# A change to a kernel

A Trainium2 kernel in raw Bass. Each change is traced through the code before it is run; then its result is given, and at the end why.

## The inputs

The reference program's inputs, by name, type and shape:

~~~text
x: float32 [6250, 256]
src: int32 [100000]
dst: int32 [100000]
edge_attr_4: float32 [100000, 4]
edge_attr_8: float32 [100000, 8]
node_vec1: float32 [6250, 1]
L0_gnn_W_gc: float32 [256, 256]
L0_gnn_b_gc: float32 [256]
L0_gnn_W_res: float32 [256, 256]
L0_gnn_b_res: float32 [256]
L0_gnn_Wg: float32 [256, 64]
L0_gnn_bg: float32 [64]
L0_gnn_w1: float32 [64, 256, 512]
L0_gnn_b1: float32 [64, 512]
L0_gnn_w2: float32 [64, 512, 256]
L0_gnn_b2: float32 [64, 256]
L0_gnn_gamma: float32 [256]
L0_gnn_beta: float32 [256]
L1_gnn_w_neigh: float32 [256, 256]
L1_gnn_w_self: float32 [256, 256]
L1_gnn_b_self: float32 [256]
L2_gnn_W_conv: float32 [256, 128]
L2_gnn_b_conv: float32 [128]
L2_gnn_W_lin: float32 [128, 256]
L2_gnn_b_lin: float32 [256]
L3_gnn_sc_w0: float32 [64, 64]
L3_gnn_sc_w1: float32 [64, 64]
L3_gnn_lin1_w0: float32 [64, 64]
L3_gnn_lin1_w1: float32 [64, 64]
L3_gnn_fc_w1: float32 [8, 64]
L3_gnn_fc_w2: float32 [64, 256]
L3_gnn_lin2_w00: float32 [64, 64]
L3_gnn_lin2_w01: float32 [64, 64]
L3_gnn_lin2_w10: float32 [64, 64]
L3_gnn_lin2_w11: float32 [64, 64]
~~~

## The kernel

This version passes the check below. Parts that the changes do not touch are left out, as marked.

~~~python
from contextlib import ExitStack
import numpy as np
import concourse.bass as bass
from concourse import mybir
F32 = mybir.dt.float32
I32 = mybir.dt.int32
U32 = mybir.dt.uint32
BF16 = mybir.dt.bfloat16
ALU = mybir.AluOpType
ACT = mybir.ActivationFunctionType
AX_X = mybir.AxisListType.X
ds = bass.ds
N = 6250
E = 100000
D = 256
P = 125
T = N // P
Q = 128
# ... lines 19 to 27 left out
X_EXP = 64
# ... lines 29 to 32 left out
MUL = 64
# ... lines 34 to 38 left out
    def __init__(self, eng, sem, base=0):
        self.eng, self.sem, self.base, self.n = eng, sem, base, 0
# ... lines 41 to 44 left out
def for_tiles(eng, count, body, ahead=(), ring=2, turns=False):
    def call(f, t, b, turn):
        f(t, b, turn if turns else is_zero(turn))
    def step(t, b, turn, last_b):
        for lead, f in ahead:
            if last_b is None or last_b + lead < ring:
                call(f, t + lead, (b + lead) % ring, turn + (b + lead) // ring)
        call(body, t, b, turn)
    for lead in sorted({k for k, _ in ahead}, reverse=True):
        for k, f in ahead:
            if k == lead:
                for t in range(k):
                    call(f, t, t % ring, 0)
    for t in range(ring):
        step(t, t, 0, None)
    if count > 2 * ring:
        with eng.Fori(1, count // ring - 1) as i:
            for b in range(ring):
# ... lines 63 to 68 stand in the diff
        skip_runtime_bounds_check_because="the table of windows is clamped to these bounds where it is written")[1]
def is_zero(turn):
    return isinstance(turn, int) and turn == 0
def carry_wait(eng, sem):
    eng.sem_inc(sem, 1)
def dram(nc, name, shape, dt=F32):
    return nc.dram_tensor(name, shape, dt, kind="Internal").ap()
def bc(ap, axis, shape):
    return ap.unsqueeze(axis).broadcast_to(shape)
class Net:
    def __init__(self, nc, ctx, a):
        self.nc, self.a = nc, a
        def sb(name, shape, dt=F32):
            return ctx.enter_context(nc.sbuf_tensor(name, shape, dt))
        self.x = sb("x_res", [P, T, D])
        self.acc_full = sb("acc", [Q, T * 2 * D])
        self.acc = self.acc_full[0:P, :]
# ... lines 86 to 99 left out
        self.ones = sb("ones", [Q, Q])
# ... lines 101 to 103 left out
        self.ra = sb("ra", [P, T])
        self.rb = sb("rb", [P, T])
        self.root_out = sb("root_out", [P, T])
        self.root_in = sb("root_in", [P, T])
        self.root_loop = sb("root_loop", [P, T])
        self.mean_in = sb("mean_in", [P, T])
        self.rc = sb("rc", [P, T])
        self.rstd = sb("rstd", [P, T])
        self.nmr = sb("nmr", [P, T])
        self.eps = sb("eps", [Q, 1])
        self.bank = [ctx.enter_context(nc.psum_tensor(f"bank{i}", [Q, 512], F32)) for i in range(8)]
# ... lines 115 to 119 left out
class Phase:
    def __init__(self, net, name):
        self.net, self.nc, self.name = net, net.nc, name
# ... lines 123 to 131 left out
    def sb(self, name, shape, dt=F32):
        return self.ctx.enter_context(self.nc.sbuf_tensor(f"{self.name}_{name}", shape, dt))
    def sem(self, name):
        sem = self.nc.alloc_semaphore(f"{self.name}_{name}")
        self.net.used.append(sem)
        return sem
# ... lines 138 to 163 left out
def prepare(net, buf):
    a = net.a
    COLS = 8
    with net.phase("prep") as ph:
# ... lines 168 to 181 left out
        CLEAR = 18
        zero, s_clear = ph.sb("zero", [Q, CLEAR * D]), ph.sem("clear")
# ... lines 184 to 186 left out
        below, count = net.below, ph.sb("count", [P, T])
# ... lines 188 to 195 left out
        s_const, s_x, s_ids = ph.sem("const"), ph.sem("x"), [ph.sem("src"), ph.sem("dst")]
# ... lines 197 to 199 left out
        s_past, s_sum, s_copies, s_zero = ph.sem("past"), ph.sem("sum"), ph.sem("copies"), ph.sem("zero")
# ... lines 201 to 337 left out
def group_edges(net):
# ... lines 339 to 348 left out
    with net.phase("group") as ph:
        count, offset, junk = ph.sb("count", [P, T]), ph.sb("offset", [P, T]), ph.sb("junk", [P, T])
        to = [ph.sb(f"to{b}", [P, 1], I32) for b in (0, 1)]
        rec = [(ph.sb(f"ids{b}", [P, 2], I32), ph.sb(f"attr{b}", [P, 4]), ph.sb(f"scal{b}", [P, 8])) for b in (0, 1)]
        rows = [ph.sb(f"rows{b}", [P, 8]) for b in (0, 1)]
        cols = [ph.sb(f"cols{b}", [8, P]) for b in (0, 1)]
        s_step, s_count, s_offset, s_place = ph.sem("step"), ph.sem("count"), ph.sem("offset"), ph.sem("place")
        s_rec, s_to, s_sent = [ph.sem("rec0"), ph.sem("rec1")], ph.sem("to"), [ph.sem("sent0"), ph.sem("sent1")]
        s_idle, s_grouped, s_rows = ph.sem("idle"), ph.sem("grouped"), [ph.sem("rows0"), ph.sem("rows1")]
        s_turned, s_flat, s_stored = ph.sem("turned"), ph.sem("flat"), [ph.sem("stored0"), ph.sem("stored1")]
        def unordered(eng):
            return eng.If(eng.value_load(net.flag[0:1, 0:1], min_val=0, max_val=E) > 0)
        with ph.block() as block:
            @block.vector
            def _(dve):
                with unordered(dve):
# ... lines 365 to 380 left out
                    def stage(t, b, first):
                        if not first:
                            dve.wait_ge(s_sent[b], (t - b) * 24)
                        dve.tensor_copy(to[b][:, :], place[:, ds(t, 1)]).then_inc(s_to, 1)
                    for_tiles(dve, EC, stage)
                    def copy(t, b, first):
                        dve.wait_ge(s_turned, t + 1)
                        if not first:
                            dve.wait_ge(s_stored[b], (t - b) * 8)
                        dve.tensor_copy(cols[b][:, :], net.bank[b][0:8, 0:P]).then_inc(s_flat, 1)
                    for_tiles(dve, EC, copy)
            @block.tensor
            def _(pe):
                with unordered(pe):
                    pe.wait_ge(s_count, 1)
                    pe.matmul(net.bank[0][0:P, 0:T], net.tri[0:P, 0:P], count[:, :], start=True, stop=False,
                              skip_group_check=True)
                    pe.matmul(net.bank[0][0:P, 1:T], net.ones[0:P, 0:P], net.below[:, 0:T - 1], start=False, stop=True,
                              skip_group_check=True).then_inc(s_offset, 1)
                    def turn(t, b, first):
                        pe.wait_ge(s_rows[b], (t - b) * 8 + 16)
                        if not first:
                            pe.wait_ge(s_flat, t - 1)
                        pe.transpose(net.bank[b][0:8, 0:P], rows[b][:, :], net.ident[0:P, 0:P]).then_inc(s_turned, 1)
                    for_tiles(pe, EC, turn)
            @block.sync
            def _(sp):
                with unordered(sp):
                    def load(t, b, first):
# ... lines 410 to 436 left out
            def _(act):
                with unordered(act):
                    def store(t, b, first):
                        act.wait_ge(s_flat, t + 1)
                        act.dma_start(net.scal_t[:, ds(P * t, P)], cols[b][:, :]).then_inc(s_stored[b], 16)
                    for_tiles(act, EC, store)
                    for b in (0, 1):
                        act.wait_ge(s_stored[b], 8 * EC)
def load_windows(net):
    with net.phase("windows") as ph:
# ... lines 447 to 449 left out
        s_got, s_flat, s_turned = ph.sem("got"), ph.sem("flat"), ph.sem("turned")
        of_src, of_dst = net.bank[0:2], net.bank[2:4]
        with ph.block() as block:
# ... lines 453 to 459 left out
            def _(dve):
# ... lines 461 to 465 left out
                dve.wait_ge(s_turned, 2 * GROUPS_W)
# ... lines 467 to 471 left out
            def _(pe):
                for g in range(GROUPS_W):
                    pe.wait_ge(s_flat, 2 * g + 2)
                    k, c = divmod(g, GROUPS_W // 2)
                    for of, to in ((src[g], of_src[k]), (dst[g], of_dst[k])):
                        pe.transpose(to[:, WG * c:WG * (c + 1)], of[:, :], net.ident[0:WG, 0:WG]).then_inc(s_turned, 1)
def node_row(view, t):
    return view[:, ds(t, 1), :].rearrange("p a d -> p (a d)")
STORE = 5
HOT_W = 126
def tiles_of(table, first):
    return table[ds(P * first, P * STORE), :].rearrange("(t p) d -> p t d", p=P)
def aggregate(net, tag, table, degrees=False, split=False, root=None, shift=None):
    sums = D + 1 if degrees else D
    acc = net.acc_view(D)
    GROUPS = 4
    PER = WPI // GROUPS
    AHEAD = 12
    HOTS, HOT_AHEAD = 8, 6
    BANKS = 4
    with net.phase(tag) as ph:
        msg = [ph.sb(f"msg{r}", [Q, sums]) for r in range(WPI)]
        hot = [ph.sb(f"hot{r}", [Q, HOT_W]) for r in range(HOTS)]
        idx = [ph.sb(f"idx{g}", [Q, PER], I32) for g in range(GROUPS)]
# ... lines 496 to 508 stand in the diff
            shift_cols = ph.sb("shift_cols", [Q, P])
        loads = 1 + len(root[1]) if root else 3 if shift else 0
        if split:
            whole = ph.sb("whole", [Q, SPLIT])
            parts = [ph.sb(f"part{k}", [Q, SPLIT], BF16) for k in range(3)]
            s_whole, s_parts, s_split = ph.sem("whole"), ph.sem("parts"), ph.sem("split")
            flat_in = net.scal_t.rearrange("k n -> (k n)").rearrange("(p c) -> p c", p=Q)
            flat_out = [net.scal_parts[k].rearrange("k n -> (k n)").rearrange("(p c) -> p c", p=Q) for k in range(3)]
# ... lines 517 to 519 left out
        with ph.block() as block:
            @block.gpsimd
            def _(pool):
                if degrees:
                    for r in range(WPI):
                        pool.memset(msg[r][:, D:sums], 1.0).then_inc(s_ones, 1)
                def body(i, tile, last):
                    for g in range(GROUPS):
                        pool.wait_ge(s_idx, GROUPS * i + g + 1)
                        carry_wait(pool, s_idle)
                        for r in range(PER):
                            pool.indirect_dma_start(
                                out=msg[PER * g + r][:, 0:D], out_offset=None, in_=table[:, :],
# ... lines 533 to 536 left out
            def _(dve):
                def stage(i, r):
                    if r % PER == 0:
                        dve.wait_ge(s_sum, WPI * i + r + PER)
                        dve.tensor_copy(idx[r // PER][:, :].bitcast(F32),
                                        net.src_w[:, ds(WPI * i + r, PER)].bitcast(F32)).then_inc(s_idx, 1)
# ... lines 543 to 545 left out
                def add(i, w, tile):
                    dve.wait_ge(s_sum, WPI * i + w + 1 + WPI)
                    dve.wait_ge(s_add, WPI * i + w + BANKS)
                    row, bank = node_row(acc, tile), net.bank[w % BANKS]
                    if degrees:
                        count = net.deg_in[:, ds(tile, 1)]
                        dve.tensor_tensor(count, count, bank[0:P, D:D + 1], ALU.add)
                    dve.tensor_tensor(row, row, bank[0:P, 0:D], ALU.add).then_inc(s_add, 1)
# ... lines 554 to 564 left out
                def body(i, tile, last):
                    tiles = load_values(dve, net.win_tab[0:1, ds(WPI * i, WPI)], T - 1)
                    for w in range(WPI):
# ... lines 568 to 578 left out
                        if w == 11 and tile and root and to_x:
                            dve.wait_ge(s_root, i + 1)
                            row = node_row(net.x, i)
                            dve.tensor_tensor(row, row, side[0:P, 0:D], ALU.add).then_inc(s_rooted, 1)
                        if w == 11 and tile and shift:
                            row = node_row(net.x, i)
# ... lines 585 to 589 left out
                dve.sem_inc(s_add, BANKS)
                if degrees:
                    dve.memset(net.deg_in[:, :], 0.0).then_inc(s_const, 1)
                    dve.wait_ge(s_const, 1)
                if shift:
                    dve.wait_ge(s_ones, 16 * loads)
                    dve.tensor_scalar(shift_cols[:, :], net.ones[:, 0:P], shift_c[:, :], None, ALU.mult).then_inc(s_const, 1)
                    dve.wait_ge(s_root, 1)
                iterations(dve, body)
            @block.tensor
            def _(pe):
                pe.sem_inc(s_sum, WPI)
                if degrees:
                    pe.wait_ge(s_ones, WPI + 16 * loads)
                else:
                    pe.wait_ge(s_ones, 16 * loads)
                if shift:
                    pe.wait_ge(s_const, 1)
                    pe.matmul(side[0:P, 0:D], shift_cols[:, :], shift_w[:, :], start=True, stop=False)
                    pe.matmul(side[0:P, 0:D], net.ones[0:1, 0:P], shift_b[:, :], start=False, stop=True).then_inc(s_root, 1)
                def body(i, tile, last):
                    for w in range(WPI):
                        pe.wait_ge(s_hot, WPI * i + w + 1)
                        pe.wait_ge(s_add, WPI * i + w + 1)
                        pe.wait_ge(s_msg[w], 16 * i + 16)
# ... lines 615 to 640 stand in the diff
                            act.dma_start(flat_out[k][:, ds(SPLIT * i, SPLIT)], parts[k][:, :]).then_inc(s_parts, 16)
                if root or split:
                    iterations(act, body)
                if split:
                    act.wait_ge(s_parts, 48 * STEPS + 48)
            @block.sync
            def _(sp):
                if root:
                    sp.dma_start(root_w[:, :, :], in_chunks(weights)).then_inc(s_ones, 16)
                    for k, b in enumerate(biases):
                        sp.dma_start(root_b[k:k + 1, :], b.unsqueeze(0)).then_inc(s_ones, 16)
                if shift:
                    sp.dma_start(shift_c[:, :], conv_b.unsqueeze(1)).then_inc(s_ones, 16)
                    sp.dma_start(shift_w[:, :], lin_w).then_inc(s_ones, 16)
                    sp.dma_start(shift_b[:, :], lin_b.unsqueeze(0)).then_inc(s_ones, 16)
                if split:
                    sp.sem_inc(s_split, 5)
                    sp.sem_inc(s_parts, 48)
                    with sp.Fori(0, STEPS) as i:
                        sp.wait_ge(s_split, 5 * i + 5)
                        sp.dma_start(whole[:, :], flat_in[:, ds(SPLIT * i, SPLIT)]).then_inc(s_whole, 16)
def node_cols(net, t):
    return net.acc_full[:, T * D:2 * T * D].rearrange("p (t d) -> p t d", d=D)[:, ds(t, 1), 0:2 * P].rearrange(
# ... lines 664 to 798 stand in the diff
        cols = [ph.sb(f"cols{b}", [Q, chunks, P]) for b in (0, 1)]
        turned, product = net.bank[0:2], net.bank[2:4]
        s_w, s_staged, s_turned, s_copied = ph.sem("w"), ph.sem("staged"), ph.sem("turned"), ph.sem("copied")
        s_product, s_finished, s_step = ph.sem("product"), ph.sem("finished"), ph.sem("step")
        s_stored, s_before = [ph.sem("stored0"), ph.sem("stored1")], ph.sem("before")
        loads = load(None, ph, None)
        with ph.block() as block:
            @block.sync
            def _(sp):
                load(sp, ph, s_w)
                if store:
                    def body(g, b, first):
                        sp.wait_ge(s_finished, STORE * g + STORE)
                        sp.dma_start(tiles_of(store[0], STORE * g), store[1][b][:, :, :]).then_inc(s_stored[b], 16)
                    for_tiles(sp, T // STORE, body)
                    for b in (0, 1):
                        sp.wait_ge(s_stored[b], 16 * (T // STORE // 2))
            @block.scalar
            def _(act):
                def body(t, b, first):
                    if before:
                        act.wait_ge(s_before, t + 1)
                    if not first:
                        act.wait_ge(s_turned, t - 1)
                    stage(act, t, rows[b]).then_inc(s_staged, 1)
                for_tiles(act, T, body)
            @block.tensor
            def _(pe):
                def turn(t, b, first):
                    pe.wait_ge(s_staged, t + 1)
                    for c in range(chunks):
                        mm = pe.transpose(turned[b][:, c * P:(c + 1) * P], rows[b][:, c * Q:(c + 1) * Q],
                                          net.ident[0:P, 0:P])
                    mm.then_inc(s_turned, 1)
                def body(t, b, first):
                    pe.wait_ge(s_copied, t + 1)
                    if not first:
                        pe.wait_ge(s_finished, t - 1)
                    products(pe, cols[b], product[b]).then_inc(s_product, 1)
# ... lines 838 to 840 left out
            def _(dve):
                def copy(t, b, turn):
                    dve.wait_ge(s_turned, t + 1)
                    to, of = cols[b % 2][:, :, :].rearrange("p c n -> p (c n)"), turned[b % 2][:, 0:chunks * P]
                    if "bias" in net.got:
                        ins = dve.tensor_scalar(to, of, net.got["bias"][:, :], None, ALU.add)
                    else:
                        ins = dve.tensor_copy(to, of)
                    ins.then_inc(s_copied, 1)
                def body(t, b, turn):
                    dve.wait_ge(s_product, t + 1)
                    if store and b % STORE == 0 and not is_zero(turn):
                        dve.wait_ge(s_stored[b // STORE], 16 * turn)
                    step = Chain(dve, s_step, t * steps)
                    row = store[1][b // STORE][:, b % STORE, :] if store else None
                    finish(dve, step, t, row, product[b % 2]).then_inc(s_finished, 1)
                    assert step.n == steps
# ... lines 858 to 860 left out
                for_tiles(dve, T, body, ahead=((4, prior), (1, copy)) if before else ((1, copy),), ring=2 * STORE,
                          turns=True)
def loader(*items):
    def load(sp, ph, sem):
# ... lines 865 to 869 left out
        for name, _, pairs in items:
# ... lines 871 to 880 left out
def experts(net, buf, outb):
    nc, a = net.nc, net.a
    xm = net.acc_view(D)
    with ExitStack() as ctx:
        def sb(name, shape, dt=F32):
            return ctx.enter_context(nc.sbuf_tensor(f"moe_{name}", shape, dt))
# ... lines 887 to 901 left out
        def stage(act, t, rows):
            return act.activation(rows[:, :], node_row(xm, t), ACT.Copy)
        def products(pe, cols, po):
            for c in (0, 1):
                mm = pe.matmul(po[0:P, 0:X_EXP], cols[:, c, :], net.got["wg"][:, c, :], start=(c == 0), stop=(c == 1))
            return mm
# ... lines 908 to 919 left out
            before = ph.sb("before", [P, T, X_EXP])
# ... lines 921 to 927 left out
            s_rows, s_diff, s_exp, s_zero = ph.sem("rows"), ph.sem("diff"), ph.sem("exp"), ph.sem("zero")
# ... lines 929 to 1020 left out
            s_idle = ph.sem("idle")
            s_row, s_to, s_sent = ph.sem("row"), ph.sem("to"), [ph.sem("sent0"), ph.sem("sent1")]
# ... lines 1023 to 1025 left out
                    def body(t, b, first):
                        if not first:
                            act.wait_ge(s_sent[b], (t - b) * 16)
                        act.activation(row[b][:, :], node_row(xm, t), ACT.Copy).then_inc(s_row, 1)
# ... lines 1030 to 1032 left out
                    def body(t, b, first):
                        if not first:
                            dve.wait_ge(s_sent[b], (t - b) * 16)
                        dve.tensor_copy(to[b][:, :].bitcast(F32), node_row(put, t).bitcast(F32)).then_inc(s_to, 1)
# ... lines 1037 to 1051 left out
        with net.phase("ffn") as ph:
            R = RING = 6
            KD, KH = D // Q, HID // Q
# ... lines 1055 to 1060 left out
            ones = ph.sb("ones", [3, Q], BF16)
# ... lines 1062 to 1069 left out
            s_turned, s_copied, s_hidden, s_gelu = ph.sem("turned"), ph.sem("copied"), ph.sem("hidden"), ph.sem("gelu")
            s_product, s_res, s_stored = ph.sem("product"), ph.sem("res"), [ph.sem("st0"), ph.sem("st1")]
# ... lines 1072 to 1087 left out
                    def body(t, b, turn):
                        e = pool.value_load(exp_tab[0:1, ds(t, 1)], min_val=0, max_val=X_EXP - 1)
                        r = b % R
                        if not is_zero(turn):
                            pool.wait_ge(s_product, t - R + 1)
                        pool.dma_start(rows[r][:, :], buf[ds(Q * t, Q), :]).then_inc(s_in[r], 16)
                        pool.dma_start(b2[r][:, :], net.b2_parts[:, ds(e, 1), :].rearrange("k e d -> k (e d)")).then_inc(s_in[r], 16)
# ... lines 1095 to 1149 left out
                    def copy(t, b, turn):
                        dve.wait_ge(s_turned, t + 1)
                        if not (is_zero(turn) and b < 2):
                            dve.wait_ge(s_hidden, t - 1)
                        dve.tensor_copy(cols[b % 2][:, :, :].rearrange("p c n -> p (c n)"),
                                        turned[b % 2][:, 0:D]).then_inc(s_copied, 1)
                    def body(t, b, turn):
                        dve.wait_ge(s_product, t + 1)
                        if not (is_zero(turn) and b < 2):
                            dve.wait_ge(s_stored[b % 2], 8 * (t - b % 2))
                        dve.tensor_copy(res[b % 2][:, :], product[b % 2][:, 0:D]).then_inc(s_res, 1)
                    for_tiles(dve, MT, body, ahead=((2, copy),), ring=RING, turns=True)
        with net.phase("take") as ph:
            R = 5
            got = [[ph.sb(f"got{b}{k}", [P, D]) for k in (0, 1)] for b in range(R)]
            of = [ph.sb(f"of{b}", [P, 2], I32) for b in range(R)]
            s_idle = ph.sem("idle")
            s_of, s_got, s_y, s_step = ph.sem("of"), [ph.sem(f"got{b}") for b in range(R)], ph.sem("y"), ph.sem("step")
# ... lines 1168 to 1185 left out
                    def body(t, b, turn):
                        dve.wait_ge(s_got[b], 32 * turn + 32)
                        step = Chain(dve, s_step, t)
                        y = node_row(xm, t)
                        step(dve.scalar_tensor_tensor(y, got[b][0][:, :], gate[:, ds(t, 1), 0], y, ALU.mult, ALU.add))
                        dve.scalar_tensor_tensor(y, got[b][1][:, :], gate[:, ds(t, 1), 1], y,
                                                 ALU.mult, ALU.add).then_inc(s_y, 1)
# ... lines 1193 to 1195 left out
                    def body(t, b, turn):
                        pe.wait_ge(s_y, t + 1)
                        pe.matmul(net.bank[0][0:P, 0:D], net.ones[0:P, 0:P], node_row(xm, t),
                                  start=is_zero(t), stop=is_zero(t - (T - 1)))
# ... lines 1200 to 1207 left out
        mean, scale = ph.sb("mean", [P, D]), ph.sb("scale", [P, D])
        gamma, beta = ph.sb("gamma", [P, D]), ph.sb("beta", [P, D])
        s_w, s_all, s_step, s_yc, s_sq = ph.sem("w"), ph.sem("all"), ph.sem("step"), ph.sem("yc"), ph.sem("sq")
        s_var, s_root, s_beta = ph.sem("var"), ph.sem("root"), ph.sem("beta")
# ... lines 1212 to 1256 left out
def tensor_product_edges(net, table):
    a = net.a
    acc = net.acc_view(2 * D)
    R = 8
    with net.phase("tp") as ph:
# ... lines 1262 to 1274 left out
        s_idx, s_src, s_idle = ph.sem("idx"), [ph.sem(f"src{r}") for r in range(R)], ph.sem("idle")
# ... lines 1276 to 1282 left out
        with ph.block() as block:
            @block.sync
            def _(sp):
# ... lines 1286 to 1289 left out
                for k in range(3):
                    for m in range(3):
                        row = 8 * (3 * k + m)
# ... lines 1293 to 1306 left out
                def body(w, b, first):
                    if b % 2 == 0:
                        pool.wait_ge(s_idx, w + 2)
                        carry_wait(pool, s_idle)
                    pool.indirect_dma_start(
                        out=src[b][:, :], out_offset=None, in_=table[:, :],
                        in_offset=bass.IndirectOffsetOnAxis(ap=idx[b // 2][:, b % 2:b % 2 + 1], axis=0)).then_inc(s_src[b], 16)
# ... lines 1314 to 1321 left out
                def body(w, b, first):
                    act.wait_ge(s_hot, w + 1)
                    act.wait_ge(s_attr[b], 4 * (w - b) + 32)
                    if not fresh(first, b, 4):
                        act.wait_ge(s_sum, w - 3)
                    for c in range(4):
                        ins = act.activation(hots[b % 4][:, c, :], hot[b][:, :], ACT.Copy, scale=attr[b][:, c:c + 1])
                    ins.then_inc(s_hots, 1)
                for_tiles(act, WINDOWS, body, ahead=((2, hidden),), ring=R)
            @block.tensor
            def _(pe):
# ... lines 1333 to 1343 left out
                def body(w, b, first):
# ... lines 1345 to 1351 left out
                    for c in range(3):
                        mm = pe.matmul(out[:, 4 + c:8:3 - c, :], h[:, 1 + c, :], m[:, 4:6 + c:1 + c, :],
# ... lines 1354 to 1360 left out
            def _(dve):
                dve.wait_ge(s_fc, 16 * 5)
                split_parts(Chain(dve, s_fc1), dve, [part[:, :] for part in fc1_parts], fc1[:, :])
                dve.tensor_scalar(fc2[:, 0:3, :], fc2[:, 0:3, :], 1.679 * MUL ** -0.5, None, ALU.mult).then_inc(s_fcs, 1)
                dve.tensor_scalar(fc2[:, 3, :], fc2[:, 3, :], 1.679 * MUL ** -0.5 * 3 ** -0.5, None, ALU.mult).then_inc(s_fcs, 1)
                def stage(w, b, first):
# ... lines 1367 to 1374 left out
                def add(w, tile, bank, very_first):
                    dve.wait_ge(s_sum, w + 1)
                    if not very_first:
                        dve.wait_ge(s_add, w)
                    row = node_row(acc, tile)
                    dve.tensor_tensor(row, row, bank[0:P, :], ALU.add).then_inc(s_add, 1)
                def body(w, b, first):
# ... lines 1382 to 1388 left out
                    dve.tensor_tensor(m[:, 0:8:4, :], wv[:, 0:2, :], sv[:, 0:1, :].broadcast_to([Q, 2, MUL]), ALU.mult)
                    quad = m.rearrange("p (g k) n -> p g k n", g=2)[:, :, 1:4, :]
                    dve.tensor_tensor(quad, bc(wv[:, 2:4, :], 2, [Q, 2, 3, MUL]),
                                      bc(sv[:, 1:4, :], 1, [Q, 2, 3, MUL]), ALU.mult).then_inc(s_msg, 1)
# ... lines 1393 to 1397 left out
                for_tiles(dve, WINDOWS, body, ahead=((4, stage),), ring=R)
# ... lines 1399 to 1401 left out
def gnn_kernel(nc, a, out):
    with ExitStack() as ctx:
        net = Net(nc, ctx, a)
        table0, table1 = dram(nc, "table0", [N, D]), dram(nc, "table1", [N, D])
        table2, table3 = dram(nc, "table2", [N, D]), dram(nc, "table3", [N, D])
        buf, outb = dram(nc, "token_rows", [TOK_ROWS, D]), dram(nc, "expert_rows", [TOK_ROWS, D])
        prepare(net, buf)
        group_edges(net)
        load_windows(net)
        acc512 = net.acc_view(2 * D)
        sums, rest = net.acc[:, 0:T * D], net.acc[:, T * D:2 * T * D]
# ... lines 1413 to 1439 stand in the diff
                mm = pe.matmul(made[:, c * D:(c + 1) * D], net.got["conv_t"][:, c * Q:(c + 1) * Q], net.got["lin"][:, :],
                               start=(c == 0), stop=True, skip_group_check=True)
            return mm
        table_stage(net, "tab2", table2, loader(
# ... lines 1444 to 1450 stand in the diff
        def stage3(act, t, rows):
            relu_norm3 = dict(bias=net.nmr[:, ds(t, 1)], scale=net.rstd[:, ds(t, 1)])
            xr = node_row(net.x, t)
# ... lines 1454 to 1478 stand in the diff
            def stage4(act, t, rows):
                of = node_row(acc512, t).rearrange("p (b u) -> p b u", u=MUL)
                to = rows[:, :].rearrange("p (b u) -> p b u", u=MUL)
                act.activation(to[:, 0, :], of[:, 0, :], ACT.Copy)
                act.activation(to[:, 1, :], of[:, 7, :], ACT.Copy)
                act.activation(to[:, 2:8:2, :], of[:, 4:7, :], ACT.Copy)
                return act.activation(to[:, 3:8:2, :], of[:, 1:4, :], ACT.Copy)
            def products4(pe, cols, po):
                w = net.got["w"]
                for c in range(4):
                    mm = pe.matmul(po[0:P, c * MUL:(c + 1) * MUL], cols[:, c, :], w[:, min(c, 1), :], start=(c == 0),
                                   stop=True, skip_group_check=True)
                return mm
            def finish4(dve, step, t, row, po):
                xr = node_row(net.x, t)
                sc = net.rc[:, ds(t, 1)]
                dve.scalar_tensor_tensor(row[:, 0:MUL], po[0:P, 0:MUL], sc, xr[:, 0:MUL], ALU.mult, ALU.add)
                return dve.scalar_tensor_tensor(row[:, MUL:D].rearrange(parts, c=3),
                                                po[0:P, MUL:D].rearrange("p (c u) -> p c u", c=3), sc,
                                                xr[:, MUL:D].rearrange(parts, c=3), ALU.mult, ALU.add)
            node_stage(net, "node4", 4, loader(("w", [Q, 2, MUL], lambda w: [
                (w[MUL * h:MUL * (h + 1), k, :], a["L3_gnn_lin2_w" + n][:, :])
                for k, h, n in ((0, 0, "00"), (0, 1, "01"), (1, 0, "10"), (1, 1, "11"))])),
                stage4, products4, finish4, steps=0, store=(out, out4))
def root_of_degree(net, tag, degree, wanted):
    with net.phase(tag) as ph:
        s_clip, s_root, s_step = ph.sem("clip"), ph.sem("root"), ph.sem("step")
        roots = [to for to, _, rooted in wanted if rooted]
        with ph.block() as block:
            @block.vector
            def _(dve):
# ... lines 1510 to 1512 left out
                dve.wait_ge(s_root, len(roots))
# ... lines 1514 to 1516 left out
            def _(act):
                act.wait_ge(s_clip, len(wanted))
                for to in roots:
                    act.activation(to[:, :], to[:, :], ACT.Sqrt).then_inc(s_root, 1)
def load_node_attr(net):
    inv_mul = MUL ** -0.5
    c_s, c_x = float(np.sin(np.pi / 8)), float(np.cos(np.pi / 8))
    with net.phase("attr") as ph:
        s_w, s_t = ph.sem("w"), ph.sem("t")
        rows = ph.sb("rows", [T, P])
        with ph.block() as block:
            @block.sync
            def _(sp):
                sp.dma_start(rows[:, :], net.a["node_vec1"].rearrange("(t p) k -> t (p k)", p=P)).then_inc(s_w, 16)
# ... lines 1531 to 1576 left out
~~~

## The check

Each version is built for the chip and then run in the instruction-level simulator with its race detector on. The run must end, and the outputs must be finite and agree with the reference within bounds. A version can fail by a data race, a semaphore race, a deadlock, NaN or inf, wrong values, a read of memory that it has not written, or a refusal by the build. The simulator fills memory that was never written with NaN and refuses most reads of bytes that still belong to an earlier tile.

## Change 1, to the kernel above

~~~diff
--- before.py
+++ after.py
@@ -63,6 +63,12 @@
                 step(ring * i + b, b, i, None)
     for b in range(ring):
         step(count - ring + b, b, count // ring - 1, b)
+def staggered(count, *steps):
+    most = max(lead for lead, _ in steps)
+    for at in range(-most, count):
+        for lead, f in steps:
+            if 0 <= at + lead < count:
+                f(at + lead)
 def load_values(eng, row, most):
     return eng.bass.values_load_multi_w_load_instructions(
         row, engines=[eng.engine], min_val=0, max_val=most,
@@ -496,13 +502,11 @@
         s_idx, s_idle = ph.sem("idx"), ph.sem("idle")
         s_msg = [ph.sem(f"msg{r}") for r in range(WPI)]
         s_hot, s_sum, s_add = ph.sem("hot"), ph.sem("sum"), ph.sem("add")
-        s_ones, s_const, s_taken, s_root, s_rooted = (ph.sem("ones"), ph.sem("const"), ph.sem("taken"), ph.sem("root"),
-                                                      ph.sem("rooted"))
+        s_ones, s_const, s_root, s_rooted = ph.sem("ones"), ph.sem("const"), ph.sem("root"), ph.sem("rooted")
         side = net.bank[BANKS]
         if root:
             weights, biases, to_x = root
             root_w, root_b = ph.sb("root_w", [Q, 2, D]), ph.sb("root_b", [len(biases), D])
-            root_cols = ph.sb("root_cols", [Q, 2 * P])
         if shift:
             conv_b, lin_w, lin_b = shift
             shift_c, shift_w, shift_b = ph.sb("shift_c", [Q, 1]), ph.sb("shift_w", [Q, D]), ph.sb("shift_b", [1, D])
@@ -615,26 +619,20 @@
                         pe.matmul(net.bank[w % BANKS][0:P, 0:sums], hot[w % HOTS][:, 0:P], msg[w][:, :],
                                   start=True, stop=True).then_inc(s_sum, 1)
                         if w == 5 and tile and root:
-                            pe.wait_ge(s_taken, i + 1)
-                            pe.wait_ge(s_rooted, i + 1)
+                            if i:
+                                pe.wait_ge(s_rooted, i)
                             for c in (0, 1):
-                                pe.matmul(side[0:P, 0:D], root_cols[:, c * P:(c + 1) * P], root_w[:, c, :],
+                                pe.matmul(side[0:P, 0:D], node_cols(net, i)[:, c * P:(c + 1) * P], root_w[:, c, :],
                                           start=(c == 0), stop=False)
                             pe.matmul(side[0:P, 0:D], net.ones[0:len(biases), 0:P], root_b[:, :],
                                       start=False, stop=True).then_inc(s_root, 1)
                 iterations(pe, body)
             @block.scalar
             def _(act):
-                if root:
-                    act.sem_inc(s_rooted, 1)
                 def body(i, tile, last):
-                    if root and tile:
-                        act.wait_ge(s_rooted, i + 1)
-                        act.activation(root_cols[:, :], node_cols(net, i), ACT.Copy).then_inc(s_taken, 1)
-                        if not to_x:
-                            act.wait_ge(s_root, i + 1)
-                            carry_wait(act, s_idle)
-                            act.activation(node_root(net, i), side[0:P, 0:D], ACT.Copy).then_inc(s_rooted, 1)
+                    if root and tile and not to_x:
+                        act.wait_ge(s_root, i + 1)
+                        act.activation(node_root(net, i), side[0:P, 0:D], ACT.Copy).then_inc(s_rooted, 1)
                     if split:
                         act.wait_ge(s_split, 5 * i + 10)
                         for k in range(3):
@@ -664,135 +662,136 @@
         "p a n -> p (a n)")
 def node_root(net, t):
     return node_row(net.acc[:, T * D:2 * T * D].rearrange("p (t d) -> p t d", d=D), t)
-def table_stage(net, tag, table, load, stage, products, emit, make_w=None, by=None, keep=True, clear=None,
-                clear_sums=False, init=False):
+def table_stage(net, tag, table, load, stage, products, scale, make_w=None, by=None, keep=True, clear=None,
+                clear_sums=False, init=False, after=None):
     RING = 2 * STORE
     with net.phase(tag) as ph:
-        rows = [ph.sb(f"rows{b}", [P, D]) for b in (0, 1)]
-        cols = [ph.sb(f"cols{b}", [Q, 2 * P]) for b in (0, 1)]
+        rows = [ph.sb(f"rows{b}", [P, D]) for b in range(STORE)]
+        ring = [ph.sb(f"cols{b}", [Q, 2 * P]) for b in range(STORE if not keep else 0)]
         out = [ph.sb(f"out{b}", [P, STORE, D]) for b in (0, 1)]
         stats, mv, nothing = ph.sb("stats", [P, RING, 6]), ph.sb("mv", [P, RING, 2]), ph.sb("nothing", [P, D])
-        turned, product, made = net.bank[0:2], net.bank[2:4], net.bank[4]
+        turned, product, made, beside = net.bank[0:2], net.bank[2:4], net.bank[4], net.bank[5:7]
         s_w, s_made, s_w_ready = ph.sem("w"), ph.sem("made"), ph.sem("w_ready")
         s_updated, s_stat, s_aggr, s_root, s_recip, s_norm = (ph.sem("updated"), ph.sem("stat"), ph.sem("aggr"), ph.sem("root"),
                                                               ph.sem("recip"), ph.sem("norm"))
         s_staged, s_turned, s_copied = ph.sem("staged"), ph.sem("turned"), ph.sem("copied")
-        s_product, s_emitted, s_init = ph.sem("product"), ph.sem("emitted"), ph.sem("init")
-        s_stored, s_clear, s_kept = [ph.sem("stored0"), ph.sem("stored1")], ph.sem("clear"), ph.sem("kept")
-        s_zero, s_idle = ph.sem("zero"), ph.sem("idle")
+        s_product, s_emitted, s_init, s_after = ph.sem("product"), ph.sem("emitted"), ph.sem("init"), ph.sem("after")
+        s_stored, s_clear, s_zero = [ph.sem("stored0"), ph.sem("stored1")], ph.sem("clear"), ph.sem("zero")
         loads = load(None, ph, None)
         acc = net.acc_view(D)
-        def whole_group(t, turn, b):
-            return 2 * turn + b // STORE + 1
+        def cols(t):
+            return node_cols(net, t) if keep else ring[t % STORE][:, :]
+        def slot(t):
+            return out[t // STORE % 2][:, t % STORE, :]
         def group(table_2d, t):
-            return table_2d[:, ds(t - (STORE - 1), STORE)]
+            return table_2d[:, t - (STORE - 1):t + 1]
+        def last_of_group(t):
+            return t % STORE == STORE - 1
         with ph.block() as block:
             @block.sync
             def _(sp):
                 load(sp, ph, s_w)
-                def body(g, b, first):
+                for g in range(T // STORE):
                     sp.wait_ge(s_emitted, STORE * g + STORE)
-                    sp.dma_start(tiles_of(table, STORE * g), out[b][:, :, :]).then_inc(s_stored[b], 16)
-                for_tiles(sp, T // STORE, body)
+                    sp.dma_start(tiles_of(table, STORE * g), out[g % 2][:, :, :]).then_inc(s_stored[g % 2], 16)
                 for b in (0, 1):
                     sp.wait_ge(s_stored[b], 16 * (T // STORE // 2))
             @block.gpsimd
             def _(pool):
                 if clear is not None:
                     pool.memset(clear, 0.0).then_inc(s_clear, 1)
-                if keep:
-                    def kept(t, b, turn):
-                        pool.wait_ge(s_copied, t + 1)
-                        pool.tensor_copy(node_cols(net, t), cols[b % 2][:, :]).then_inc(s_kept, 1)
-                    for_tiles(pool, T, kept, ring=RING, turns=True)
                 if clear_sums:
                     pool.memset(nothing[:, :], 0.0).then_inc(s_zero, 1)
                     pool.wait_ge(s_zero, 1)
-                    def wipe(t, b, turn):
+                    for t in range(T):
                         pool.wait_ge(s_updated, t + 1)
                         pool.tensor_copy(node_row(acc, t), nothing[:, :]).then_inc(s_clear, 1)
-                    for_tiles(pool, T, wipe, ring=RING, turns=True)
                 if init:
-                    def first_sum(t, b, turn):
+                    for t in range(T):
                         pool.wait_ge(s_emitted, t + 1)
-                        pool.tensor_copy(node_row(acc, t), out[b // STORE][:, b % STORE, :]).then_inc(s_init, 1)
-                    for_tiles(pool, T, first_sum, ring=RING, turns=True)
+                        pool.tensor_copy(node_row(acc, t), slot(t)).then_inc(s_init, 1)
             @block.scalar
             def _(act):
-                def root(t, b, turn):
-                    if b % STORE == STORE - 1:
+                def root(t):
+                    if last_of_group(t):
                         act.wait_ge(s_aggr, t + 1)
-                        act.activation(group(net.rstd, t), mv[:, b - STORE + 1:b + 1, 1], ACT.Sqrt,
+                        act.activation(group(net.rstd, t), mv[:, (t - STORE + 1) % RING:t % RING + 1, 1], ACT.Sqrt,
                                        bias=net.eps[0:P, :]).then_inc(s_root, 1)
-                def relu(t, b, turn):
-                    if b % STORE == 0:
-                        act.wait_ge(s_norm, t + STORE)
-                    if not (is_zero(turn) and b < 2):
-                        act.wait_ge(s_turned, t - 1)
-                    stage(act, t, rows[b % 2]).then_inc(s_staged, 1)
-                def copy(t, b, turn):
+                def relu(t):
+                    if t % STORE == 0:
+                        act.wait_ge(s_norm, t // STORE + 1)
+                    if t >= STORE:
+                        act.wait_ge(s_turned, t - STORE + 1)
+                    stage(act, t, rows[t % STORE]).then_inc(s_staged, 1)
+                def copy(t):
                     act.wait_ge(s_turned, t + 1)
-                    if not (is_zero(turn) and b < 2):
-                        act.wait_ge(s_product, t - 1)
-                        if keep:
-                            act.wait_ge(s_kept, t - 1)
-                    act.activation(cols[b % 2][:, :], turned[b % 2][:, 0:2 * P], ACT.Copy).then_inc(s_copied, 1)
+                    if not keep and t >= STORE:
+                        act.wait_ge(s_product, t - STORE + 1)
+                    act.activation(cols(t), turned[t % 2][:, 0:2 * P], ACT.Copy).then_inc(s_copied, 1)
+                def emit(t):
+                    act.wait_ge(s_product, t + 1)
+                    if t >= RING and t % STORE == 0:
+                        act.wait_ge(s_stored[t // STORE % 2], 16 * (t // RING))
+                    if t >= RING and init:
+                        act.wait_ge(s_init, t - RING + 1)
+                    act.activation(slot(t), product[t % 2][0:P, 0:D], ACT.Copy,
+                                   scale=1.0 if scale is None else scale[:, t:t + 1]).then_inc(s_emitted, 1)
                 if make_w:
                     act.wait_ge(s_made, 1)
                     act.activation(net.got["w"][:, :, :].rearrange("p c n -> p (c n)"), made[:, :], ACT.Copy).then_inc(s_w_ready, 1)
-                for_tiles(act, T, copy, ahead=((8, root), (2, relu)), ring=RING, turns=True)
+                staggered(T, (9, root), (5, relu), (2, copy), (0, emit))
             @block.tensor
             def _(pe):
-                def turn(t, b, turn):
+                def turn(t):
                     pe.wait_ge(s_staged, t + 1)
-                    if not (is_zero(turn) and b < 2):
+                    if t >= 2:
                         pe.wait_ge(s_copied, t - 1)
                     for c in (0, 1):
-                        mm = pe.transpose(turned[b % 2][:, c * P:(c + 1) * P], rows[b % 2][:, c * Q:(c + 1) * Q],
+                        mm = pe.transpose(turned[t % 2][:, c * P:(c + 1) * P], rows[t % STORE][:, c * Q:(c + 1) * Q],
                                           net.ident[0:P, 0:P])
                     mm.then_inc(s_turned, 1)
-                def body(t, b, turn):
+                def body(t):
                     pe.wait_ge(s_copied, t + 1)
-                    if not (is_zero(turn) and b < 2):
+                    if t >= 2:
                         pe.wait_ge(s_emitted, t - 1)
-                    products(pe, cols[b % 2], product[b % 2]).then_inc(s_product, 1)
+                        if after:
+                            pe.wait_ge(s_after, t - 1)
+                    products(pe, cols(t), product[t % 2], beside[t % 2]).then_inc(s_product, 1)
                 pe.wait_ge(s_w, 16 * loads)
                 if make_w:
                     make_w(pe, made).then_inc(s_made, 1)
                     pe.wait_ge(s_w_ready, 1)
-                for_tiles(pe, T, body, ahead=((1, turn),), ring=RING, turns=True)
+                staggered(T, (2, turn), (0, body))
             @block.vector
             def _(dve):
-                def change(t, b, turn):
+                def change(t):
                     row = node_row(net.x, t)
-                    dve.scalar_tensor_tensor(row, node_row(acc, t), by[:, ds(t, 1)], row,
-                                             ALU.mult, ALU.add).then_inc(s_updated, 1)
-                def measure(t, b, turn):
+                    dve.scalar_tensor_tensor(row, node_row(acc, t), by[:, t:t + 1], row, ALU.mult, ALU.add).then_inc(s_updated, 1)
+                def measure(t):
                     if by is not None:
                         dve.wait_ge(s_updated, t + 1)
-                        carry_wait(dve, s_idle)
-                    dve.bn_stats(stats[:, b, :], node_row(net.x, t)).then_inc(s_stat, 1)
-                def gather(t, b, turn):
+                    dve.bn_stats(stats[:, t % RING, :], node_row(net.x, t)).then_inc(s_stat, 1)
+                def gather(t):
                     dve.wait_ge(s_stat, t + 1)
-                    carry_wait(dve, s_idle)
-                    dve.bn_aggr(mv[:, b, :], stats[:, b, :]).then_inc(s_aggr, 1)
-                def norm(t, b, turn):
-                    if b % STORE == STORE - 1:
-                        dve.wait_ge(s_root, whole_group(t, turn, b))
+                    dve.bn_aggr(mv[:, t % RING, :], stats[:, t % RING, :]).then_inc(s_aggr, 1)
+                def norm(t):
+                    if last_of_group(t):
+                        g = t // STORE + 1
+                        dve.wait_ge(s_root, g)
                         rstd, nmr = group(net.rstd, t), group(net.nmr, t)
                         dve.reciprocal(rstd, rstd).then_inc(s_recip, 1)
-                        dve.wait_ge(s_recip, whole_group(t, turn, b))
-                        dve.scalar_tensor_tensor(nmr, mv[:, b - STORE + 1:b + 1, 0], -1.0, rstd, ALU.mult,
-                                                 ALU.mult).then_inc(s_norm, STORE)
-                def body(t, b, turn):
+                        dve.wait_ge(s_recip, g)
+                        dve.scalar_tensor_tensor(nmr, mv[:, (t - STORE + 1) % RING:t % RING + 1, 0], -1.0, rstd, ALU.mult,
+                                                 ALU.mult).then_inc(s_norm, 1)
+                def add(t):
                     dve.wait_ge(s_product, t + 1)
-                    if b % STORE == 0 and not is_zero(turn):
-                        dve.wait_ge(s_stored[b // STORE], 16 * turn)
-                    if init and not is_zero(turn):
-                        dve.wait_ge(s_init, t - (RING - 1))
-                    emit(dve, t, out[b // STORE][:, b % STORE, :], product[b % 2]).then_inc(s_emitted, 1)
-                ahead = ((9, measure), (8, gather), (6, norm))
-                for_tiles(dve, T, body, ahead=((10, change),) + ahead if by is not None else ahead, ring=RING, turns=True)
+                    after(dve, t, beside[t % 2]).then_inc(s_after, 1)
+                steps = ((14, measure), (13, gather), (11, norm))
+                if by is not None:
+                    steps = ((15, change),) + steps
+                if after:
+                    steps += ((0, add),)
+                staggered(T, *steps)
 def node_stage(net, tag, chunks, load, stage, products, finish, steps=0, store=None, before=None):
     with net.phase(tag) as ph:
         rows = [ph.sb(f"rows{b}", [P, chunks * Q]) for b in (0, 1)]
@@ -1413,27 +1412,21 @@
         def relu_norm(act, t, rows):
             return act.activation(rows[:, :], node_row(net.x, t), ACT.Relu, bias=net.nmr[:, ds(t, 1)],
                                   scale=net.rstd[:, ds(t, 1)])
-        def two_products(pe, cols, po):
+        def two_products(pe, cols, po, beside):
             for c in (0, 1):
                 mm = pe.matmul(po[0:P, 0:D], cols[:, c * P:(c + 1) * P], net.got["w"][:, c, :], start=(c == 0), stop=(c == 1))
             return mm
-        def scaled_by(scale):
-            def emit(dve, t, row, po):
-                return dve.tensor_scalar(row, po[0:P, 0:D], scale[:, ds(t, 1)], None, ALU.mult)
-            return emit
-        def as_it_is(dve, t, row, po):
-            return dve.tensor_copy(row, po[0:P, 0:D])
         def whole_w(of):
             return loader(("w", [Q, 2, D], lambda w: [(w[:, :, :], in_chunks(of))]))
         root_of_degree(net, "out_root", net.deg_out, ((net.root_out, ALU.max, True),))
-        table_stage(net, "tab0", table0, whole_w(a["L0_gnn_W_gc"]), relu_norm, two_products, scaled_by(net.root_out), clear=sums)
+        table_stage(net, "tab0", table0, whole_w(a["L0_gnn_W_gc"]), relu_norm, two_products, net.root_out, clear=sums)
         aggregate(net, "agg0", table0, degrees=True,
                   root=(a["L0_gnn_W_res"], (a["L0_gnn_b_gc"], a["L0_gnn_b_res"]), False))
         root_of_degree(net, "in_root", net.deg_in, ((net.root_in, ALU.max, True), (net.mean_in, ALU.max, False),
                                                     (net.root_loop, ALU.add, True)))
         experts(net, buf, outb)
         batch_norm(net)
-        table_stage(net, "tab1", table1, whole_w(a["L1_w_neigh_t"]), relu_norm, two_products, as_it_is, clear=sums)
+        table_stage(net, "tab1", table1, whole_w(a["L1_w_neigh_t"]), relu_norm, two_products, None, clear=sums)
         aggregate(net, "agg1", table1, split=True, root=(a["L1_w_self_t"], (a["L1_gnn_b_self"],), True))
         def conv_then_lin(pe, made):
             for c in (0, 1):
@@ -1444,7 +1437,7 @@
             ("w", [Q, 2, D], lambda w: []),
             ("conv_t", [Q, D], lambda w: [(w[:, :], a["L2_W_conv_t"][:, :])]),
             ("lin", [Q, D], lambda w: [(w[:, :], a["L2_gnn_W_lin"][:, :])])),
-            relu_norm, two_products, scaled_by(net.root_loop), make_w=conv_then_lin, by=net.mean_in, keep=False, init=True)
+            relu_norm, two_products, net.root_loop, make_w=conv_then_lin, by=net.mean_in, keep=False, init=True)
         aggregate(net, "agg2", table2, shift=(a["L2_gnn_b_conv"], a["L2_gnn_W_lin"], a["L2_gnn_b_lin"]))
         load_node_attr(net)
         parts = "p (u c) -> p c u"
@@ -1454,25 +1447,24 @@
             act.activation(rows[:, 0:MUL], xr[:, 0:MUL], ACT.Relu, **relu_norm3)
             return act.activation(rows[:, MUL:D].rearrange("p (c u) -> p c u", c=3),
                                   xr[:, MUL:D].rearrange(parts, c=3), ACT.Relu, **relu_norm3)
-        def products3(pe, cols, po):
+        def products3(pe, cols, po, beside):
             w = net.got["w"]
             for c in (0, 1):
                 of = cols[:, c * P:(c + 1) * P]
                 pe.matmul(po[0:P, c * Q:(c + 1) * Q], of, w[:, c, :], start=(c == 0), stop=True, skip_group_check=True)
-                mm = pe.matmul(po[0:P, D + c * Q:D + (c + 1) * Q], of, w[:, 2 + c, :], start=False,
-                               stop=True, skip_group_check=True)
+                mm = pe.matmul(beside[0:P, c * Q:(c + 1) * Q], of, w[:, 2 + c, :], start=(c == 0), stop=True,
+                               skip_group_check=True)
             return mm
-        def emit3(dve, t, row, po):
-            dve.tensor_scalar(row, po[0:P, 0:D], net.ra[:, ds(t, 1)], None, ALU.mult)
+        def add3(dve, t, po):
             xr = node_row(net.x, t)
-            dve.scalar_tensor_tensor(xr[:, 0:MUL], po[0:P, D:D + MUL], net.rb[:, ds(t, 1)], xr[:, 0:MUL],
+            dve.scalar_tensor_tensor(xr[:, 0:MUL], po[0:P, 0:MUL], net.rb[:, ds(t, 1)], xr[:, 0:MUL],
                                      ALU.mult, ALU.add)
             x1 = xr[:, MUL:D].rearrange(parts, c=3)
-            return dve.scalar_tensor_tensor(x1, po[0:P, D + MUL:2 * D].rearrange("p (c u) -> p c u", c=3),
+            return dve.scalar_tensor_tensor(x1, po[0:P, MUL:D].rearrange("p (c u) -> p c u", c=3),
                                             net.rb[:, ds(t, 1)], x1, ALU.mult, ALU.add)
         table_stage(net, "tab3", table3, loader(("w", [Q, 4, Q], lambda w: [
-            (w[:, k, :], a["L3_w_pairs"][k]) for k in range(4)])), stage3, products3, emit3, by=net.root_loop, keep=False,
-            clear=rest, clear_sums=True)
+            (w[:, k, :], a["L3_w_pairs"][k]) for k in range(4)])), stage3, products3, net.ra, by=net.root_loop, keep=False,
+            clear=rest, clear_sums=True, after=add3)
         tensor_product_edges(net, table3)
         with ExitStack() as c4:
             out4 = [c4.enter_context(nc.sbuf_tensor(f"out4_{b}", [P, STORE, D], F32)) for b in (0, 1)]
~~~

### Trace

1. Hunks in order.
- `staggered`: a Python-unrolled schedule; at each `at`, steps run in listed order on tile `at + lead`.
- `aggregate` set-up: `s_taken` and `root_cols` removed.
- `aggregate` PE and ACT bodies: the stationary operand becomes `node_cols(net, i)`; the `s_rooted` wait becomes `if i:` with value `i`; ACT loses `sem_inc(s_rooted, 1)`, the copy into `root_cols` and `carry_wait`.
- `table_stage`: `rows` grows to 5; `cols(t)` is `node_cols` or a ring of 5; `beside` = banks 5, 6; `s_after` new; `s_kept`, `s_idle` gone; `emit` moves to ACT; `s_norm` counts groups; all loops unrolled.
- Callers: `scale` replaces `emit`; `products3` writes `beside`; `add3` is new.

2. What is `i` in `aggregate`? The definition of `iterations` is left out. The printed bodies index with `ds(WPI * i, WPI)` and `node_row(net.x, i)`, and the removed ACT body carried `carry_wait(act, s_idle)`; the kernel's `group` helper used `ds` under `Fori` and is turned to plain slices only where this diff unrolls. The same phase also loops `with sp.Fori(0, STEPS) as i`. These lines point to `i` being a loop register for the middle trips. No hunk unrolls `iterations`.

3. `if i:` on such a value. The tests of a trip index in the `for_tiles` bodies go through `is_zero`, `isinstance(turn, int) and turn == 0`, which exists because the index may be a register expression. `if i:` asks Python for the truth of a run-time value. Either the builder rejects it, or the object counts as true and the wait `s_rooted >= i` is emitted, which is trivially met at i = 0 and right afterwards. This point alone does not settle the build.

4. The new stationary operand. `node_cols` is `...[:, ds(t, 1), 0:2 * P]`, and the matmul takes `node_cols(net, i)[:, c * P:(c + 1) * P]` as its first input, the weights that LDWEIGHTS loads. With a register `i` its start address is held in a register. The removed line `act.activation(root_cols[:, :], node_cols(net, i), ACT.Copy)` staged exactly these bytes into a fixed-address tile for PE, at the cost of an ACT copy and `s_taken`. The old `table_stage` did likewise: PE read `cols[b % 2]`, and Pool copied to `node_cols(net, t)` separately. `stage` in `experts` copies `node_row(xm, t)` into `rows` before PE transposes it. The one printed matmul with a trip-indexed operand, in `take`, has `node_row(xm, t)` as the moving input and `net.ones` stationary. The Trainium skill does not say whether a stationary operand may start at a register address. Every printed line, though, routes weights through a static tile, and this hunk is the first to break that. A build refusal in `agg0` is a live suspicion.

5. Order around the same matmul, if it builds. Tile 0: no wait; `side` is first written. Tile i: `pe.wait_ge(s_rooted, i)`; with the initial increment gone, `s_rooted` = i means readers of tiles 0..i-1 finished with bank 4. In `agg0` ACT writes `node_root(net, i)`, elements 12800 + 256i .. +256 on partitions 0..124, over `node_cols(i)`, elements 12800 + 256i .. +250. PE's reads of those precede the bias matmul carrying `s_root`, and ACT waits `s_root >= i + 1`. The Trainium skill, PSUM — Partial Sum Buffer, states that matmuls complete in program order, so that increment covers both reads. In `agg1` DVE waits `s_root >= i + 1` and increments `s_rooted` once per tile. Counts match.

6. Who writes `node_cols`? `tab0` and `tab1` keep the default `keep=True`; ACT's `copy(t)` writes all 128 partitions × 250 columns for t = 0..49. `clear=sums` covers elements 0..12800 only, so the Pool memset is disjoint. `tab2` and `tab3` use `ring`, 5 tiles, so `clear=rest` does not meet PE's reads. In `table_stage` t is a Python int, so that address is static.

7. DVE order, `by` given. At `at`: change(at+15), measure(at+14), gather(at+13), norm(at+11), add(at). norm(4) at at = -7 waits `s_root >= 1`; ACT root(4) waits `s_aggr >= 5`, issued at at = -9. Reuse of `mv` slot 0: gather(10) at at = -3 overwrites what root(4) and norm(4) read. norm(4) waited for root(4) at -7; gather(10) waits `s_stat >= 11`, from measure(10) at -4, issued after norm(4). Middle: gather(25) at 12 reuses slot 5, read for group ending 19, norm(19) at 8. `stats` slot 0: measure(10) at -4 follows gather(0), and norm(4)'s wait chain through `s_aggr >= 5` covers it. Slices: t = 4 gives 0:5, t = 9 gives 5:10, t = 49 gives 5:10. Both rings hold.

8. ACT order. At `at`: root(at+9), relu(at+5), copy(at+2), emit(at). root(4) at -5 precedes relu(0), which waits `s_norm >= 1`, available from step 7. relu(5) at 0 waits `s_norm >= 2`; root(9) is issued just before it, and norm(9) sits at DVE at = -2, ahead of add(0). relu(10) at 5 needs norm(14), DVE at = 3, behind add(2), which needs product(2), which needs copy(2), emit(0) and add(0), all earlier than ACT at = 5. relu(45) waits `s_norm >= 10`, the last of 10 groups. No cycle.

9. PE order: turn(at+2), body(at). turn(2) at 0 waits `s_staged >= 3` and `s_copied >= 1`. ACT's copy(2) at 0 waits `s_turned >= 3`; turn(2) precedes body(0). relu(at+5) waits `s_turned >= at + 1`, long met. emit(0) waits body(0), which needs `s_copied >= 1`. turn(3) needs copy(1); body(2) needs emit(0) and `s_after >= 1`. Ring slot: copy(5) waits `s_product >= 1` before overwriting `ring[0]`. Each wait resolves.

10. PSUM. `turned[t % 2]` is guarded by `s_copied >= t - 1`, `product` by `s_emitted`, `beside` by `s_after`. ACT reads banks 2, 3 and DVE banks 5, 6, so no two readers share one. In `products3`, `start=(c == 0)` clears each bank's bits separately; c = 1 writes columns 128..256 with bits clear and overwrites.

11. `out` reuse. emit(10) waits `s_stored[0] >= 16`, emit(15) `s_stored[1] >= 16`, emit(45) `s_stored[1] >= 64`; final waits are 80. With `init`, emit(10) waits `s_init >= 1`. Pool's write of `acc` row t follows emit(t), downstream of change(t). `add3` writes `x` row t after `s_product >= t + 1`, downstream of relu(t) and measure(t). `scale[:, t:t + 1]` is a [125, 1] fp32 pointer, which ACT accepts. SBUF grows by three 1 KiB `rows` and at most three 1000-byte `cols`.

12. Weighing. `table_stage` closes on waits, banks and values. The open points are both in the `aggregate` PE body: weights read at a trip-indexed address (step 4) and `if i:` (step 3). Both would be met while `agg0` is built, before any simulation. They depend on `i` being a register, which step 2 infers from printed lines. The forecast is a refusal by the build; a pass follows if `iterations` yields ints.

Verdict before the run: the build refuses it (chance of passing: 36 in 100).

### Result

The version passed the check. It also gave the right result on a Trainium2 chip.

## Why change 1 passed

A near version failed with a data race:

~~~text
PsumBankConflict: PSUM bank conflict (core 0): Activation READ(bank2) and the earlier DVE READ(bank2) both use PSUM bank 2, partitions 0-31, and nothing orders them: the earlier instruction is DVE instruction #8482 and engine Activation is only synchronized with DVE instructions through #8474.
[cut]
~~~

From that version to this one (the hunks that bear on the fault; one other is left out):

~~~diff
--- before.py
+++ after.py
@@ -671,5 +671,5 @@
         out = [ph.sb(f"out{b}", [P, STORE, D]) for b in (0, 1)]
         stats, mv, nothing = ph.sb("stats", [P, RING, 6]), ph.sb("mv", [P, RING, 2]), ph.sb("nothing", [P, D])
-        turned, product, made = net.bank[0:2], net.bank[2:4], net.bank[4]
+        turned, product, made, beside = net.bank[0:2], net.bank[2:4], net.bank[4], net.bank[5:7]
         s_w, s_made, s_w_ready = ph.sem("w"), ph.sem("made"), ph.sem("w_ready")
         s_updated, s_stat, s_aggr, s_root, s_recip, s_norm = (ph.sem("updated"), ph.sem("stat"), ph.sem("aggr"), ph.sem("root"),
@@ -757,5 +757,5 @@
                         if after:
                             pe.wait_ge(s_after, t - 1)
-                    products(pe, cols(t), product[t % 2]).then_inc(s_product, 1)
+                    products(pe, cols(t), product[t % 2], beside[t % 2]).then_inc(s_product, 1)
                 pe.wait_ge(s_w, 16 * loads)
                 if make_w:
@@ -786,5 +786,5 @@
                 def add(t):
                     dve.wait_ge(s_product, t + 1)
-                    after(dve, t, product[t % 2]).then_inc(s_after, 1)
+                    after(dve, t, beside[t % 2]).then_inc(s_after, 1)
                 steps = ((14, measure), (13, gather), (11, norm))
                 if by is not None:
@@ -1448,18 +1448,18 @@
             return act.activation(rows[:, MUL:D].rearrange("p (c u) -> p c u", c=3),
                                   xr[:, MUL:D].rearrange(parts, c=3), ACT.Relu, **relu_norm3)
-        def products3(pe, cols, po):
+        def products3(pe, cols, po, beside):
             w = net.got["w"]
             for c in (0, 1):
                 of = cols[:, c * P:(c + 1) * P]
                 pe.matmul(po[0:P, c * Q:(c + 1) * Q], of, w[:, c, :], start=(c == 0), stop=True, skip_group_check=True)
-                mm = pe.matmul(po[0:P, D + c * Q:D + (c + 1) * Q], of, w[:, 2 + c, :], start=False,
-                               stop=True, skip_group_check=True)
+                mm = pe.matmul(beside[0:P, c * Q:(c + 1) * Q], of, w[:, 2 + c, :], start=(c == 0), stop=True,
+                               skip_group_check=True)
             return mm
         def add3(dve, t, po):
             xr = node_row(net.x, t)
-            dve.scalar_tensor_tensor(xr[:, 0:MUL], po[0:P, D:D + MUL], net.rb[:, ds(t, 1)], xr[:, 0:MUL],
+            dve.scalar_tensor_tensor(xr[:, 0:MUL], po[0:P, 0:MUL], net.rb[:, ds(t, 1)], xr[:, 0:MUL],
                                      ALU.mult, ALU.add)
             x1 = xr[:, MUL:D].rearrange(parts, c=3)
-            return dve.scalar_tensor_tensor(x1, po[0:P, D + MUL:2 * D].rearrange("p (c u) -> p c u", c=3),
+            return dve.scalar_tensor_tensor(x1, po[0:P, MUL:D].rearrange("p (c u) -> p c u", c=3),
                                             net.rb[:, ds(t, 1)], x1, ALU.mult, ALU.add)
         table_stage(net, "tab3", table3, loader(("w", [Q, 4, Q], lambda w: [
~~~

The riskiest place is `tab3`. The change moves `emit` to ACT while `add3` stays on DVE, and both wait for `s_product >= t + 1` and neither waits for the other, so nothing orders them. In the earlier kernel `emit3` read both halves of `po` on DVE alone, so one bank was safe.

The deciding rule comes from the Trainium skill, PSUM — Partial Sum Buffer: two engines must not access one bank and quadrant at once, even if both read, and even on disjoint columns. The message agrees.

In the near version `products3` wrote `po[0:P, D + c * Q:...]` and `after` read `product[t % 2]`. Bank 2 is `product[0]`, so the reported Activation and DVE reads are likely `emit(t)` and `add3` for the same even `t`; `emit(t + 2)` already follows `add(t)` through `s_after`.

Here `beside = net.bank[5:7]` takes that half. DVE reads banks 5 and 6, and ACT reads banks 0 to 4. `pe.wait_ge(s_after, t - 1)` guards reuse of `beside`. Its `start=(c == 0)` clears that bank's own written-bits, so `c = 1` overwrites. The chip run also gave the right result.

The trace in hindsight. Steps 2, 3, 4 and 12 went wrong. Step 2 inferred that the lines "point to `i` being a loop register", but `ds` does not show that, and `sp.Fori(0, STEPS)` is SP's own loop, outside `iterations`. Step 3 took the same guess as given: it called `i` "a run-time value" and left out a plain int, for which `if i:` only skips the first wait. Step 4 admitted "The Trainium skill does not say", yet called a refusal "a live suspicion" from the kernel's habit of staging weights. Step 12 ranked that guess above the checks that had closed.

`iterations` is left out, so the print does not show the type of `i`; the result shows that the build accepts both lines. The printed lines give mixed signs: the diff adds `if i:` and drops `carry_wait(act, s_idle)`, as the unrolled `table_stage` drops its `carry_wait` calls, but the Pool body of `aggregate` keeps `carry_wait(pool, s_idle)`. With no rule broken, steps 5 to 11 supported a pass.

Step 10 named the real guard but undercounted: ACT also reads `turned` (banks 0, 1) and `made` (bank 4).

To carry over. When a change splits the evacuation of a matmul result between ACT and DVE, list the bank each one reads and check for separate banks or a wait between them, reads included. Do not forecast a build refusal from the guessed type of a loop index whose loop is not printed.
